# A change to a kernel

A Trainium2 kernel in Tile. Each change is traced through the code before it is run; then its result is given, and at the end why.

## The inputs

From the reference program:

~~~python
kernel_name = 'mk_macaron_d1_jaxref_r8_a52be8'
_drawn_inputs = setup_inputs
def setup_inputs(seed: int=0):
    np.random.seed(seed)
    _w = jnp.asarray
    def _L0_attn_setup():
        import jax, jax.numpy as jnp
        import numpy as np
        E = 256
        H = 3
        key = jax.random.key(seed)
        ks = jax.random.split(key, 6)
        B, N = (4, 256)
        x = jax.random.normal(ks[0], (B, N, E), dtype=jnp.float32)
        Wq = jax.random.normal(ks[1], (H, E, E), dtype=jnp.float32) * 0.02
        Wk = jax.random.normal(ks[2], (H, E, E), dtype=jnp.float32) * 0.02
        Wv = jax.random.normal(ks[3], (H, E, E), dtype=jnp.float32) * 0.02
        fc_w = jax.random.normal(ks[4], (E, E), dtype=jnp.float32) * 0.02
        fc_b = jax.random.normal(ks[5], (E,), dtype=jnp.float32) * 0.02
        return {'x': x, 'Wq': Wq, 'Wk': Wk, 'Wv': Wv, 'fc_w': fc_w, 'fc_b': fc_b}
    _L0_attn_in = _L0_attn_setup()
    def _L0_ffn_setup():
        import jax, jax.numpy as jnp
        import numpy as np
        B, S, H = (1, 128, 256)
        F = 128
        E = 16
        K = 2
        NS = 1
        ROUTE_SCALE = 1.0
        key = jax.random.key(seed)
        ks = jax.random.split(key, 8)
        def w(k, shape, fan_in):
            return jax.random.normal(k, shape, jnp.float32) * fan_in ** (-0.5)
        return {'hidden_states': jax.random.normal(ks[0], (B, S, H), jnp.float32), 'gate_w': w(ks[1], (H, E), H), 'expert_bias': jnp.zeros((E,), jnp.float32), 'shared_gate_w': w(ks[2], (H, F * NS), H), 'shared_up_w': w(ks[3], (H, F * NS), H), 'shared_down_w': w(ks[4], (F * NS, H), F * NS), 'experts_gate_up': w(ks[5], (E, H, 2 * F), H), 'experts_down': w(ks[6], (E, F, H), F)}
    _L0_ffn_in = _L0_ffn_setup()
    _d = {'L0_attn_x': _L0_attn_in['x'], 'L0_attn_Wq': _L0_attn_in['Wq'], 'L0_attn_Wk': _L0_attn_in['Wk'], 'L0_attn_Wv': _L0_attn_in['Wv'], 'L0_attn_fc_w': _L0_attn_in['fc_w'], 'L0_attn_fc_b': _L0_attn_in['fc_b'], 'L0_ffn_gate_w': _L0_ffn_in['gate_w'], 'L0_ffn_expert_bias': _L0_ffn_in['expert_bias'], 'L0_ffn_shared_gate_w': _L0_ffn_in['shared_gate_w'], 'L0_ffn_shared_up_w': _L0_ffn_in['shared_up_w'], 'L0_ffn_shared_down_w': _L0_ffn_in['shared_down_w'], 'L0_ffn_experts_gate_up': _L0_ffn_in['experts_gate_up'], 'L0_ffn_experts_down': _L0_ffn_in['experts_down']}
    _x0 = _d['L0_attn_x']
    _d['L0_attn_x'] = jax.random.normal(jax.random.fold_in(jax.random.key(seed), 1), (4, 512, 256), dtype=_x0.dtype)
    del _x0
    return _d
def setup_inputs(seed=0):
    import zlib
    import numpy as np
    out = dict(_drawn_inputs(seed))
    spreads = {'L0_ffn_expert_bias': (0.0, 0.1)}
    factors = {'L0_attn_Wq': 8.0,
     'L0_attn_Wk': 8.0,
     'L0_attn_Wv': 6.719,
     'L0_attn_fc_w': 7.094,
     'L0_attn_fc_b': 4.942}
    for name, (base, spread) in spreads.items():
        noise = np.random.default_rng([zlib.crc32(name.encode()), seed]).standard_normal(out[name].shape)
        drawn = base * np.exp(spread * noise) if base else spread * noise
        out[name] = jnp.asarray(drawn.astype(out[name].dtype))
    for name, factor in factors.items():
        out[name] = (out[name] * factor).astype(out[name].dtype)
    return out
~~~

## The kernel

This version passes the check below.

~~~python
from contextlib import ExitStack
from functools import partial
import concourse.bass as bass
import concourse.tile as tile
from concourse import mybir
from concourse.bass_types import dram_disjoint_views
from concourse._compat import with_exitstack
from concourse.masks import make_identity
F32 = mybir.dt.float32
BF16 = mybir.dt.bfloat16
F16 = mybir.dt.float16
I32 = mybir.dt.int32
AF = mybir.ActivationFunctionType
ALU = mybir.AluOpType
AX = mybir.AxisListType
P = 128
@with_exitstack
def tile_macaron_block(
    ctx: ExitStack,
    tc: tile.TileContext,
    x: bass.AP,
    Wq: bass.AP,
    Wk: bass.AP,
    Wv: bass.AP,
    fc_w: bass.AP,
    fc_b: bass.AP,
    gate_w: bass.AP,
    expert_bias: bass.AP,
    shared_gate_w: bass.AP,
    shared_up_w: bass.AP,
    shared_down_w: bass.AP,
    experts_gate_up: bass.AP,
    experts_down: bass.AP,
    out: bass.AP,
):
    nc = tc.nc
    B, N, H = x.shape
    NH = Wq.shape[0]
    NE = gate_w.shape[1]
    F = shared_gate_w.shape[1]
    NJ = N // P
    NC = H // P
    NT = B * NJ
    NK = 2
    NS = (NK * NT * P + NE * (P - 1)) // P
    T = NT * P
    W = H + 2
    NF = -(-(NK * (NT - NJ) * P - NE * (P - 1)) // P)
    NA = [NK * NT + NE // 2, NK * NT + NE // 2 + 2]
    DONE = [
        max(NF + NE, (NK * (b + 1) * NJ * P + NE * (P - 1)) // P) for b in range(B)
    ]
    S = T + P
    ROWS = NE * S + P
    RB = 4
    NB = NE // RB
    EPS = 1e-5
    BIG = 3.0e38
    MAGIC = 12582912.0
    WARM = {"Z0": 16, "Z1": 2, "Z2": 4, "Z3": 2}
    CEIL = 0.5 - 1.0 / (2 * P)
    assert F == P and N == 512
    const = ctx.enter_context(tc.tile_pool(name="const", bufs=1))
    weights = ctx.enter_context(tc.tile_pool(name="weights", bufs=1))
    acts = ctx.enter_context(tc.tile_pool(name="acts", bufs=1))
    small = ctx.enter_context(tc.tile_pool(name="small", bufs=4))
    route = ctx.enter_context(tc.tile_pool(name="route", bufs=1))
    work = ctx.enter_context(tc.tile_pool(name="work", bufs=2))
    att = ctx.enter_context(tc.tile_pool(name="att", bufs=2))
    dram = ctx.enter_context(tc.tile_pool(name="dram", bufs=1, space=bass.MemoryType.DRAM))
    psum = ctx.enter_context(tc.tile_pool(name="psum", bufs=3, space=bass.MemoryType.PSUM))
    eps = const.tile([P, 1], F32, tag="eps", name="eps")
    nc.vector.memset(eps, EPS)
    root = const.tile([P, 1], F32, tag="root", name="root")
    nc.scalar.activation(root, eps, AF.Sqrt)
    idle = const.tile([P, 512], BF16, tag="idle", name="idle")
    nc.vector.memset(idle, 0.0)
    nothing = psum.tile([P, 512], F32, tag="mm", name="nothing")
    groups = {}
    def mark(name, ins):
        groups.setdefault(name, []).append(ins)
        return ins
    def keep_warm(name, n):
        for _ in range(n):
            mark(name, nc.tensor.matmul(nothing, idle[:, 0:P], idle, start=True, stop=True))
    for name, n in WARM.items():
        keep_warm(name, n)
    xs = []
    for b in range(B):
        xb = acts.tile([P, NJ, H], F32, tag=f"x{b}", name=f"x{b}")
        rows = x[b].rearrange("(p j) h -> p j h", j=NJ)
        for j in range(0, NJ, 2 if b == 0 else NJ):
            js = slice(j, j + (2 if b == 0 else NJ))
            nc.sync.dma_start(out=xb[:, js], in_=rows[:, js])
        xs.append(xb)
    def load_rows(dram, name, eng):
        t = weights.tile([P, NC, dram.shape[1]], F32, tag=name, name=name)
        eng.dma_start(out=t, in_=dram.rearrange("(c p) f -> p c f", p=P))
        return t
    wr = load_rows(gate_w, "wr", nc.scalar)
    bias_bc = const.tile([P, NE], F32, tag="bias_bc", name="bias_bc")
    nc.scalar.dma_start(out=bias_bc, in_=expert_bias.partition_broadcast(P))
    sg = load_rows(shared_gate_w, "sg", nc.scalar)
    su = load_rows(shared_up_w, "su", nc.scalar)
    sd = weights.tile([P, H], F32, tag="sd", name="sd")
    nc.scalar.dma_start(out=sd, in_=shared_down_w)
    fcb_bc = const.tile([P, H], F32, tag="fcb_bc", name="fcb_bc")
    nc.sync.dma_start(out=fcb_bc, in_=fc_b.partition_broadcast(P))
    fcw = load_rows(fc_w, "fcw", nc.sync)
    watts = []
    for i, w in enumerate((Wq, Wk, Wv)):
        wi = att.tile([P, NH, NC, H], F32, tag="ex", name=f"w{i}", bufs=3)
        nc.sync.dma_start(out=wi, in_=w.rearrange("h (c p) f -> p h c f", p=P))
        watts.append(wi)
    gu = weights.tile([P, NE, NC, 2 * F], F32, tag="gu", name="gu")
    dn = weights.tile([P, NE, H], F32, tag="dn", name="dn")
    for e in range(0, NE, 4):
        nc.sync.dma_start(
            out=gu[:, e : e + 4],
            in_=experts_gate_up[e : e + 4].rearrange("e (c p) f -> p e c f", p=P),
        )
    for e in range(0, NE, 8):
        nc.sync.dma_start(
            out=dn[:, e : e + 8], in_=experts_down[e : e + 8].rearrange("e p h -> p e h")
        )
    ident = const.tile([P, P], F32, tag="ident", name="ident")
    make_identity(nc, ident)
    def iota(name, pattern, base, mult, dtype=F32):
        n = 1
        for _, k in pattern:
            n *= k
        t = const.tile([P, n], dtype, tag=name, name=name)
        nc.gpsimd.iota(
            t, pattern=pattern, base=base, channel_multiplier=mult,
            allow_small_or_imprecise_dtypes=True,
        )
        return t
    rev = iota("rev", [[-1, NE]], NE, 0)
    col = iota("col", [[1, P]], 0, 0)
    spare = iota("spare", [[P, NS]], NK * T, 1)
    place = iota("place", [[T, NK], [N, B], [1, NJ]], 0, NJ)
    place = place.rearrange("p (k t) -> p k t", k=NK)
    starts = iota("starts", [[0, B], [S, NE]], 0, 0)
    region = const.tile([P, NE], BF16, tag="region", name="region")
    nc.gpsimd.memset(region, 0.0)
    nc.gpsimd.tensor_copy(region[0:1, :], starts[0:1, 0:NE])
    nowhere = const.tile([P, W], F32, tag="nowhere", name="nowhere")
    nc.gpsimd.memset(nowhere, 0.0)
    nc.gpsimd.memset(nowhere[:, H : H + 1], 1.0e6)
    ones = const.tile([P, P], BF16, tag="ones", name="ones")
    nc.gpsimd.memset(ones, 1.0)
    one_e = const.tile([P, B * NE], F32, tag="one_e", name="one_e")
    nc.gpsimd.memset(one_e, 1.0)
    slots = iota("slots", [[1, B * NE + 1]], 0, 0)
    expert = iota("expert", [[0, B], [1, NE]], 0, 0)
    row = iota("row", [[0, 1]], 0, 1)
    before = const.tile([P, P], BF16, tag="before", name="before")
    nc.vector.tensor_scalar(before, col, row[:, 0:1], None, ALU.is_gt)
    EP = P // NE
    ahead = iota("ahead", [[-EP, NE]], 0, 1)
    first_p = iota("first_p", [[EP * RB, NB]], 0, 0)
    mine, at_p = (const.tile([P, NE], F32, tag=n, name=n) for n in ("mine", "at_p"))
    sum_p = const.tile([P, 1], F32, tag="sum_p", name="sum_p")
    behind = const.tile([P, NB], F32, tag="behind", name="behind")
    nc.vector.tensor_scalar(mine, ahead, 0.0, None, ALU.is_ge)
    nc.vector.scalar_tensor_tensor(mine, ahead, EP - 0.5, mine, ALU.is_lt, ALU.mult)
    nc.vector.scalar_tensor_tensor(at_p, ahead, float(RB), starts[:, 0:NE], ALU.mult, ALU.add)
    nc.vector.tensor_tensor(at_p, at_p, mine, ALU.mult)
    nc.vector.tensor_reduce(sum_p, at_p, AX.X, ALU.add)
    nc.vector.tensor_scalar(behind, first_p, sum_p[:, 0:1], None, ALU.add)
    def in_turn(*names):
        for one, two in zip(names, names[1:]):
            for ins in groups[two]:
                after(ins, groups[one][-1])
    def after(ins, other):
        info = mybir.DependencyInfo(mybir.DependencyClass.NoSync, mybir.DependencyReason.DATA)
        tc.add_manual_dep(ins.ins, other.ins.name, info, reason="order")
    def apart(ins, others):
        for other in others:
            tc.declare_no_dep(ins.ins, other.ins, reason="other rows")
    normed, rooted, copied = {}, {}, {}
    def moments(b, n, on_act=False):
        mv = small.tile([P, NJ, 2], F32, tag="mv", name=f"mv_{n}")
        for j in range(NJ):
            st = small.tile([P, 6], F32, tag="st", name=f"st_{n}_{j}")
            nc.vector.bn_stats(out=st, in_=xs[b][:, j, :])
            nc.vector.bn_aggr(out=mv[:, j, :], in_=st)
        std = small.tile([P, NJ], F32, tag="std", name=f"std_{n}")
        rooted[n] = mark(f"root {n}", nc.scalar.activation(std, mv[:, :, 1], AF.Sqrt, bias=eps))
        rstd = small.tile([P, NJ], F32, tag="rstd", name=f"rstd_{n}")
        last = nc.vector.reciprocal(rstd, std)
        off = None
        if on_act:
            off = small.tile([P, NJ], F32, tag="off", name=f"off_{n}")
            last = nc.vector.scalar_tensor_tensor(
                off, mv[:, :, 0], -1.0, rstd, ALU.mult, ALU.mult
            )
        return mv, rstd, off, last
    def layernorm_T(b, which, dispatch=False, moms=None):
        n = f"{which}_{b}"
        mv, rstd, off, _ = moms or moments(b, n)
        pts = [psum.tile([P, N], F32, tag="dn", name=f"pt_{n}_{c}") for c in range(NC)]
        rows = (
            partial(att.tile, tag="y", bufs=4) if n in ("ln0_2", "ln0_3")
            else partial(work.tile, tag="xn", bufs=4)
        )
        xn = [rows([P, NJ, W], F32, name=f"xn_{n}_{k}") for k in range(NK if dispatch else 1)]
        for j in range(NJ):
            if off is not None and n != "ln0_1":
                mark(f"norm {n}", nc.scalar.activation(
                    xn[0][:, j, 0:H], xs[b][:, j, :], AF.Identity,
                    bias=off[:, j : j + 1], scale=rstd[:, j : j + 1],
                ))
            else:
                normed[n] = nc.vector.tensor_scalar(
                    xn[0][:, j, 0:H], xs[b][:, j, :], mv[:, j, 0:1], rstd[:, j : j + 1],
                    ALU.subtract, ALU.mult,
                )
            for c in range(NC):
                mark(f"T{n}", nc.tensor.transpose(
                    pts[c][:, j * P : (j + 1) * P], xn[0][:, j, c * P : (c + 1) * P], ident
                ))
        xnT = acts.tile([P, NC, N], F32, tag=f"xnT{b}", name=f"xnT_{n}")
        ins = mark(f"copy {n}", nc.scalar.copy(xnT[:, 0, :], pts[0]))
        if off is not None or n == "ln0_0":
            ins = mark(f"copy {n}", nc.scalar.copy(xnT[:, 1, :], pts[1]))
        else:
            nc.vector.tensor_copy(xnT[:, 1, :], pts[1])
        copied[n] = ins
        return xnT, xn
    class Ffn:
        def __init__(self, which):
            self.w = which
            self.xn_d = dram.tile([ROWS, W], F32, tag=f"xn_d_{which}", name=f"xn_d_{which}")
            self.y_d = dram.tile(
                [NK * T + NS * P, H], F32, tag=f"y_d_{which}", name=f"y_d_{which}"
            )
            self.xn_v = dram_disjoint_views(self.xn_d, NK * NT + NB)
            self.y_v = dram_disjoint_views(self.y_d, NS)
            self.xnT = {}
            self.psr = psum.tile([P, 512], F32, tag="rt", name=f"psr_{which}", bufs=1)
            self.seen = route.tile([P, B + 1, NE], BF16, tag=f"seen{which}", name=f"seen_{which}")
            nc.gpsimd.memset(self.seen[:, 0, :], 0.0)
            self.fill = nc.sync.dma_start(out=self.xn_d[NE * S : ROWS, :], in_=nowhere)
            nc.sync.dma_start(out=self.y_d[NK * T : NK * T + P, :], in_=nowhere[:, 0:H])
            n = NT * NE
            self.counts = self.psr[:, n : n + B * NE]
            self.tops = self.te("tops", (B + 1) * NE)
            self.used = self.te("used", B * NE)
            nc.gpsimd.memset(self.tops[:, 0:NE], 0.0)
            nc.gpsimd.memset(self.used[:, (B - 1) * NE :], 0.0)
            self.fetched, self.ys, self.flips, self.behind, self.routed = [], [], [], None, None
            self.scatters, self.blank, self.first, self.xgs = [[] for _ in range(B)], [], [], {}
            self.xn, self.s, self.got, self.up = {}, {}, {}, {}
        def scores(self, b, moms=None):
            w = self.w
            xnT, xn = layernorm_T(b, f"ln{w}", True, moms)
            self.xnT[b], self.xn[b] = xnT, xn
            for j in range(NJ):
                t = b * NJ + j
                for c in range(NC):
                    mark(f"S{w}_{b}", nc.tensor.matmul(
                        self.psr[:, t * NE : (t + 1) * NE],
                        xnT[:, c, j * P : (j + 1) * P],
                        wr[:, c, :],
                        start=(c == 0),
                        stop=(c == NC - 1),
                    ))
        def double(self, b):
            a, c = self.xn[b]
            mark(f"double {self.w}_{b}", nc.scalar.copy(c[:, :, 0:H], a[:, :, 0:H]))
        def gate(self, b):
            s = self.s[b] = small.tile(
                [P, NJ, NE], F32, tag="s", name=f"s_{self.w}_{b}", bufs=3
            )
            self.gated = mark(f"gate {self.w}_{b}", nc.scalar.activation(
                s,
                self.psr[:, b * NJ * NE : (b + 1) * NJ * NE].rearrange("p (t e) -> p t e", e=NE),
                AF.Sigmoid,
            ))
        def router(self, b):
            w, s, xn = self.w, self.s[b], self.xn[b]
            ts = slice(b * NJ, (b + 1) * NJ)
            def t3(name):
                return small.tile([P, NJ, NE], F32, tag=name, name=f"{name}_{w}_{b}", bufs=2)
            def tk(name):
                return small.tile([P, NK, NJ], F32, tag=name, name=f"{name}_{w}_{b}", bufs=2)
            def t2(name):
                return small.tile([P, NJ], F32, tag=name, name=f"{name}_{w}_{b}", bufs=2)
            def over_e(t):
                return t.unsqueeze(2).to_broadcast([P, NJ, NE])
            def over_t(t):
                return t.unsqueeze(1).to_broadcast([P, NJ, NE])
            def over_k(t):
                return t.unsqueeze(1).to_broadcast([P, NK, NJ, NE])
            key = t3("key")
            ones_k = small.tile([P, NK, NJ, NE], BF16, tag="one", name=f"one_{w}_{b}", bufs=2)
            nc.vector.tensor_tensor(key, s, over_t(bias_bc), ALU.add)
            for k in range(NK):
                top, first = t2(f"top{k}"), t2(f"first{k}")
                eq, one = t3(f"eq{k}"), ones_k[:, k]
                nc.vector.tensor_reduce(top, key, AX.X, ALU.max)
                nc.vector.tensor_tensor(eq, key, over_e(top), ALU.is_equal)
                nc.vector.tensor_tensor(eq, eq, over_t(rev), ALU.mult)
                nc.vector.tensor_reduce(first, eq, AX.X, ALU.max)
                nc.vector.tensor_tensor(one, over_t(rev), over_e(first), ALU.is_equal)
                if k == 0:
                    nc.vector.scalar_tensor_tensor(key, one, -BIG, key, ALU.mult, ALU.add)
            rank = psum.tile([P, 512], F32, tag="rk", name=f"psk_{w}_{b}", bufs=1)
            n = NJ * NE
            def count(name, out, lhs, rhs, start=False, stop=False):
                mark(f"{name}{w}_{b}", nc.tensor.matmul(out, lhs, rhs, start=start, stop=stop))
            count("K", rank[:, 0:n], ones, over_t(region), start=True)
            count("K", rank[:, 0:n], ones, over_t(self.seen[:, b, :]))
            for k in range(NK):
                for j in range(NJ - 1):
                    count(
                        "KL"[k], rank[:, (j + 1) * NE : n], ones,
                        ones_k[:, k, j : j + 1, :].to_broadcast([P, NJ - 1 - j, NE]),
                    )
                count("KL"[k], rank[:, 0:n], before, ones_k[:, k], stop=(k == NK - 1))
            rank3 = rank[:, 0:n].rearrange("p (t e) -> p t e", e=NE)
            rk = small.tile([P, NK, NJ, NE], F32, tag="rk", name=f"rk_{w}_{b}", bufs=2)
            nc.vector.tensor_tensor(rk, ones_k, over_k(rank3), ALU.mult)
            r = tk("r")
            nc.vector.tensor_reduce(r, rk, AX.X, ALU.add)
            pos = small.tile([P, NK, NJ], I32, tag="pos", name=f"pos_{w}_{b}", bufs=2)
            self.placed = nc.vector.tensor_copy(pos, r)
            new = small.tile([P, NE], F32, tag="new", name=f"new_{w}_{b}", bufs=2)
            nc.vector.tensor_reduce(
                new, ones_k.rearrange("p k t e -> p e (k t)"), AX.X, ALU.add
            )
            nc.vector.tensor_tensor(self.seen[:, b + 1, :], self.seen[:, b, :], new, ALU.add)
            sk4 = small.tile([P, NK, NJ, NE], F32, tag="sk4", name=f"sk4_{w}_{b}", bufs=2)
            sk, den, rec = tk("sk"), t2("den"), t2("rec")
            nc.vector.tensor_tensor(sk4, ones_k, over_k(s), ALU.mult)
            nc.vector.tensor_reduce(sk, sk4, AX.X, ALU.add)
            nc.vector.scalar_tensor_tensor(
                den, sk[:, 0, :], 1e-20, sk[:, 1, :], ALU.add, ALU.add
            )
            nc.vector.reciprocal(rec, den)
            for k in range(NK):
                self.last = nc.vector.scalar_tensor_tensor(
                    xn[k][:, :, H + 1], sk[:, k, :], 0.5, rec, ALU.mult, ALU.mult
                )
                nc.gpsimd.tensor_copy(xn[k][:, :, H], place[:, k, ts])
                for j in range(NJ):
                    ins = nc.gpsimd.indirect_dma_start(
                        out=self.xn_v[k * NT + b * NJ + j],
                        out_offset=bass.IndirectOffsetOnAxis(ap=pos[:, k, j : j + 1], axis=0),
                        in_=xn[k][:, j, :], in_offset=None,
                    )
                    apart(ins, [self.fill, *self.first])
                    self.scatters[b].append(ins)
        def count(self, b0, b1):
            for b in range(b0, b1):
                mark(f"C{self.w}_{b}", nc.tensor.matmul(
                    self.counts[:, b * NE : (b + 1) * NE], ones, self.seen[:, b + 1, :],
                    start=True, stop=True,
                ))
        def ends(self):
            held, sum_e = self.te("held"), self.te("sum_e", 1)
            self.end = route.tile([P, NB], I32, tag="end", name=f"end_{self.w}")
            nc.vector.tensor_tensor(held, mine, self.counts[:, (B - 1) * NE :], ALU.mult)
            nc.vector.tensor_reduce(sum_e, held, AX.X, ALU.add)
            self.last = nc.vector.tensor_scalar(self.end, behind, sum_e[:, 0:1], None, ALU.add)
        def empty(self):
            self.blank_rows = work.tile([P, RB, W], F32, tag="xn", name=f"blank_{self.w}", bufs=4)
            mark(f"blank {self.w}", nc.scalar.copy(
                self.blank_rows, nowhere.unsqueeze(1).to_broadcast([P, RB, W])
            ))
        def blanks(self):
            for i in range(NB):
                ins = nc.gpsimd.indirect_dma_start(
                    out=self.xn_v[NK * NT + i],
                    out_offset=bass.IndirectOffsetOnAxis(ap=self.end[:, i : i + 1], axis=0),
                    in_=self.blank_rows.rearrange("p r w -> p (r w)"), in_offset=None,
                )
                apart(ins, [self.fill, *self.first])
                self.blank.append(ins)
        def te(self, name, n=NE, dtype=F32):
            return route.tile([P, n], dtype, tag=name, name=f"{name}_{self.w}")
        def whole(self, name, out, x, off):
            n = x.shape[1]
            a, c = (self.te(f"{name}{i}", n) for i in "ac")
            nc.vector.tensor_scalar(a, x, 1.0 / P, off, ALU.mult, ALU.add)
            nc.vector.tensor_scalar(c, a, MAGIC, None, ALU.add)
            nc.vector.tensor_scalar(out, c, -MAGIC, None, ALU.add)
        def find(self, name, n, first):
            te = self.te
            k = n.shape[1]
            incl, less, le = te(f"{name}i", k), te(f"{name}d", k), te(f"{name}le", k)
            val, pick = te(f"{name}v", k + 1), te(f"{name}p", k + 1)
            slot, rows, ef = te(f"{name}s", 1), te(f"{name}r", 1), te(f"{name}e", 1)
            eidx, row0 = te(f"{name}x", 1, I32), te(f"{name}o", 1, I32)
            nc.vector.memset(val[:, k : k + 1], float(NE * S))
            nc.vector.tensor_tensor_scan(incl, one_e[:, 0:k], n, 0.0, ALU.mult, ALU.add)
            nc.vector.tensor_scalar(le, incl, row[:, 0:1], None, ALU.is_le)
            nc.vector.tensor_reduce(slot, le, AX.X, ALU.add)
            nc.vector.tensor_tensor(less, n, incl, ALU.subtract)
            nc.vector.scalar_tensor_tensor(
                val[:, 0:k], less, float(P), first, ALU.mult, ALU.add
            )
            nc.vector.scalar_tensor_tensor(
                pick, slots[:, 0 : k + 1], slot[:, 0:1], val, ALU.is_equal, ALU.mult
            )
            nc.vector.tensor_reduce(rows, pick, AX.X, ALU.add)
            nc.vector.scalar_tensor_tensor(rows, row, float(P), rows, ALU.mult, ALU.add)
            nc.vector.tensor_scalar(row0, rows, float(NE * S), None, ALU.min)
            nc.vector.scalar_tensor_tensor(
                pick[:, 0:k], slots[:, 0:k], slot[:, 0:1], expert[:, 0:k], ALU.is_equal, ALU.mult
            )
            nc.vector.tensor_reduce(ef, pick[:, 0:k], AX.X, ALU.add)
            self.last = nc.vector.tensor_copy(eidx, ef)
            return incl, less, eidx, row0
        def early(self):
            te = self.te
            k = (B - 1) * NE
            full, low, n, first, left = (
                te(i, m) for i, m in
                (("full", NE), ("low", B * NE), ("fn", k), ("ff", k), ("left", k))
            )
            self.whole("t", self.tops[:, NE : B * NE], self.counts[:, 0:k], CEIL)
            self.whole("f", full, self.counts[:, k - NE : k], -CEIL)
            nc.vector.tensor_tensor(
                low.rearrange("p (b e) -> p b e", e=NE),
                self.tops[:, 0 : B * NE].rearrange("p (b e) -> p b e", e=NE),
                full.unsqueeze(1).to_broadcast([P, B, NE]), ALU.min,
            )
            nc.vector.tensor_tensor(n, low[:, NE:], low[:, 0:k], ALU.subtract)
            nc.vector.scalar_tensor_tensor(
                first, self.tops[:, 0:k], float(P), starts[:, 0:k], ALU.mult, ALU.add
            )
            _, less, *self.at_first = self.find("f", n, first)
            nc.vector.tensor_scalar(left, less, float(NF), 0.0, ALU.add, ALU.max)
            nc.vector.tensor_tensor(self.used[:, 0:k], left, n, ALU.min)
        def table(self):
            te = self.te
            k = B * NE
            n, at, first = te("rn", k), te("ra", k), te("rf", k)
            self.whole("n", self.tops[:, k:], self.counts[:, k - NE : k], CEIL)
            nc.vector.tensor_tensor(n, self.tops[:, NE:], self.tops[:, 0:k], ALU.subtract)
            nc.vector.tensor_tensor(n, n, self.used, ALU.subtract)
            nc.vector.tensor_tensor(at, self.tops[:, 0:k], self.used, ALU.add)
            nc.vector.scalar_tensor_tensor(first, at, float(P), starts, ALU.mult, ALU.add)
            incl, _, *self.at_rest = self.find("n", n, first)
            self.tiles = te("tiles", 1, I32)
            nc.vector.tensor_copy(self.tiles, incl[:, k - 1 : k])
        def load(self, i):
            xg = work.tile([P, W], F32, tag="xg", name=f"xg_{self.w}_{i}", bufs=10)
            row0, k = (self.at_first[1], i) if i < NF else (self.at_rest[1], i - NF)
            r = nc.values_load(
                row0[k : k + 1, 0:1], engines=(mybir.EngineType.SP,),
                min_val=0, max_val=ROWS - P,
                skip_runtime_bounds_check_because="no tile lies behind the last region",
            )
            ins = nc.sync.dma_start(out=xg, in_=self.xn_d[bass.ds(r, P), :])
            if self.fetched and i < NA[self.w]:
                after(ins, self.fetched[-1])
            if i < NF:
                apart(ins, [self.fill, *self.blank, *self.scatters[B - 1]])
                self.first.append(ins)
            self.xgs[i] = xg
        def loads(self):
            for i in range(NF):
                self.load(i)
        def shared_up(self, b):
            n = f"{self.w}_{b}"
            pg = psum.tile([P, N], F32, tag="mm", name=f"pg_{n}")
            pu = psum.tile([P, N], F32, tag="mm", name=f"pu_{n}")
            for ps, wt in ((pg, sg), (pu, su)):
                for c in range(NC):
                    mark(f"U{n}", nc.tensor.matmul(
                        ps, wt[:, c, :], self.xnT[b][:, c, :], start=(c == 0), stop=(c == NC - 1)
                    ))
            g = work.tile([P, N], F32, tag="g", name=f"g_{n}")
            mark(f"open {n}", nc.scalar.activation(g, pg, AF.Sigmoid))
            self.up[b] = pg, pu, g
        def shared_gate(self, b):
            pg, pu, g = self.up[b]
            h = self.up[b] = work.tile([P, N], F32, tag="h", name=f"h_{self.w}_{b}")
            nc.vector.tensor_tensor(g, g, pg, ALU.mult)
            self.last = nc.vector.tensor_tensor(h, g, pu, ALU.mult)
        def shared_down(self, b, cols=P, behind=None):
            n, h = f"{self.w}_{b}", self.up.pop(b)
            for j0 in range(0, NJ, 2):
                po = psum.tile([P, 2, H], F32, tag="dn", name=f"po_{n}_{j0}")
                for j in (j0, j0 + 1):
                    for p0 in range(0, P, cols):
                        self.shared_on_pe = mark(f"D{n}", nc.tensor.matmul(
                            po[p0 : p0 + cols, j - j0, :],
                            h[:, j * P + p0 : j * P + p0 + cols], sd, start=True, stop=True,
                        ))
                xp = xs[b][:, j0 : j0 + 2, :]
                last = nc.vector.scalar_tensor_tensor(xp, po, 0.5, xp, ALU.mult, ALU.add)
                if behind is not None:
                    after(last, behind)
            return last
        def shared(self, b, cols=P):
            self.shared_up(b)
            self.shared_gate(b)
            return self.shared_down(b, cols)
        def experts(self, i0, i1, at=None):
            w = self.w
            def turn(i, xg):
                pt = psum.tile([P, NC, P], F32, tag="dn", name=f"pxt_{w}_{i}")
                for c in range(NC):
                    ins = nc.tensor.transpose(pt[:, c, :], xg[:, c * P : (c + 1) * P], ident)
                    if self.behind is not None:
                        after(ins, self.behind)
                xt = work.tile([P, NC, P], F32, tag="xt", name=f"xt_{w}_{i}", bufs=3)
                nc.scalar.copy(xt, pt)
                return xt
            def up(i, xt):
                eidx, k = (self.at_first[0], i) if i < NF else (self.at_rest[0], i - NF)
                e = nc.values_load(
                    eidx[k : k + 1, 0:1], engines=(mybir.EngineType.PE,),
                    min_val=0, max_val=NE - 1,
                    skip_runtime_bounds_check_because="the table is a count of experts, clamped",
                )
                pg = psum.tile([P, 2 * F], F32, tag="mm", name=f"peg_{w}_{i}")
                for c in range(NC):
                    nc.tensor.matmul(
                        pg, xt[:, c, :], gu[:, bass.ds(e, 1), c, :],
                        start=(c == 0), stop=(c == NC - 1),
                    )
                sig = work.tile([P, F], F32, tag="sig", name=f"sig_{w}_{i}")
                h = work.tile([P, F], F32, tag="eh", name=f"eh_{w}_{i}", bufs=3)
                nc.scalar.activation(sig, pg[:, 0:F], AF.Sigmoid)
                ins = nc.vector.tensor_tensor(sig, sig, pg[:, 0:F], ALU.mult)
                if self.routed is not None:
                    after(ins, self.routed)
                nc.vector.tensor_tensor(h, sig, pg[:, F : 2 * F], ALU.mult)
                return e, h
            def flip(i, e, h):
                pt = psum.tile([P, P], F32, tag="dn", name=f"pht_{w}_{i}")
                nc.tensor.transpose(pt, h, ident)
                hT = work.tile([P, P], F32, tag="hT", name=f"hT_{w}_{i}", bufs=3)
                self.flips.append(nc.vector.tensor_copy(hT, pt))
                return e, hT
            def down(i, xg, e, hT):
                py = psum.tile([P, H], F32, tag="mm", name=f"pey_{w}_{i}")
                self.downed = nc.tensor.matmul(
                    py, hT, dn[:, bass.ds(e, 1), :], start=True, stop=True
                )
                y = work.tile([P, H], F32, tag="ey", name=f"ey_{w}_{i}", bufs=8)
                nc.scalar.mul(y, py, xg[:, H + 1 : W])
                ins = nc.gpsimd.indirect_dma_start(
                    out=self.y_v[i], out_offset=bass.IndirectOffsetOnAxis(ap=tos[i], axis=0),
                    in_=y, in_offset=None,
                )
                apart(ins, self.fetched)
                self.ys.append(ins)
            xgs, xts, hs, hTs, tos = self.xgs, {}, {}, {}, {}
            for i in range(i0, i1 + 3):
                if i < i1:
                    if i >= NF:
                        self.load(i)
                    tos[i] = work.tile([P, 1], I32, tag="to", name=f"to_{w}_{i}", bufs=8)
                    xts[i] = turn(i, xgs[i])
                if i0 <= i - 1 < i1:
                    hs[i - 1] = up(i - 1, xts.pop(i - 1))
                if i0 <= i - 2 < i1:
                    tc.keep_in_program_order(
                        nc.vector.tensor_tensor(
                            tos[i - 2], xgs[i - 2][:, H : H + 1], spare[:, i - 2 : i - 1], ALU.min
                        )
                    )
                    hTs[i - 2] = flip(i - 2, *hs.pop(i - 2))
                if i - 3 >= i0:
                    down(i - 3, xgs.pop(i - 3), *hTs.pop(i - 3))
                if at and i in at:
                    at[i]()
        def ask(self):
            self.n = nc.values_load(
                self.tiles[0:1, 0:1], min_val=0, max_val=NS - NF,
                skip_runtime_bounds_check_because="no routing has more tiles",
            )
        def more(self):
            with tc.If(self.n > NA[self.w] - NF):
                self.experts(NA[self.w], NS)
        def fetch(self, b, tile, parts=1):
            self.got[b] = ygs = [tile(k) for k in range(NK)]
            for j in range(0, NJ, NJ // parts):
                for k in range(NK):
                    js, r = slice(j, j + NJ // parts), k * T + b * N
                    rows = self.y_d[r : r + N, :].rearrange("(p j) h -> p j h", j=NJ)
                    ins = nc.sync.dma_start(out=ygs[k][:, js], in_=rows[:, js])
                    apart(ins, self.ys[DONE[b] :])
                    self.fetched.append(ins)
        def fetch_y(self, b, parts=1):
            self.fetch(b, lambda k: att.tile(
                [P, NJ, H], F32, tag="y", name=f"yg_{self.w}_{b}_{k}", bufs=4
            ), parts)
        def add(self, b, js=slice(0, NJ), behind=None):
            for yg in self.got[b]:
                ins = nc.vector.tensor_tensor(xs[b][:, js], xs[b][:, js], yg[:, js], ALU.add)
                if behind is not None:
                    after(ins, behind)
        def combine(self, b):
            self.fetch_y(b)
            self.add(b)
    ffn = Ffn(0)
    m = [moments(0, "ln0_0")]
    ffn.scores(0, m[0])
    with tc.issue_after(normed["ln0_0"].ins):
        m.append(moments(1, "ln0_1", True))
    ffn.gate(0)
    with tc.issue_after(copied["ln0_0"].ins):
        ffn.scores(1, m[1])
    ffn.double(0)
    ffn.double(1)
    with tc.issue_after(normed["ln0_1"].ins):
        ffn.router(0)
    ffn.gate(1)
    with tc.issue_after(ffn.last.ins):
        m.extend(moments(b, f"ln0_{b}", True) for b in (2, 3))
    A, G = [], []
    def weigh(name, h, res, lhs, rhs, by):
        t = weights.tile([P, NC, H], F32, tag=f"{name}{h}", name=f"{name}{h}")
        pw = psum.tile([P, NC, H], F32, tag="mm", name=f"pw{name}{h}")
        for ec in range(NC):
            for c in range(NC):
                mark(f"{name}{h}", nc.tensor.matmul(
                    pw[:, ec, :], lhs[:, c, ec * P : (ec + 1) * P], rhs[:, c, :],
                    start=(c == 0), stop=(c == NC - 1),
                ))
        mark(f"by {name}{h}", nc.scalar.mul(t, pw, by))
        res.append(t)
    def weigh_A(h):
        weigh("A", h, A, watts[0][:, h], watts[1][:, h], float(H) ** -0.5)
    weigh_A(0)
    ffn.shared_up(0)
    with tc.issue_after(m[3][3].ins):
        ffn.router(1)
    with tc.issue_after(ffn.last.ins), tc.issue_after(ffn.placed.ins):
        ffn.shared_gate(0)
    weigh_A(1)
    ffn.scores(2, m[2])
    ffn.gate(2)
    weigh_A(2)
    ffn.scores(3, m[3])
    ffn.double(2)
    ffn.double(3)
    with tc.issue_after(ffn.last.ins):
        ffn.router(2)
    ffn.gate(3)
    with tc.issue_after(ffn.last.ins), tc.issue_after(ffn.placed.ins):
        ffn.router(3)
    ffn.empty()
    fcT = weights.tile([P, NC, H], F32, tag="fcT", name="fcT")
    for c in range(NC):
        pt = psum.tile([P, H], F32, tag="dn", name=f"ptfc_{c}")
        for o in range(NC):
            mark("F", nc.tensor.transpose(
                pt[:, o * P : (o + 1) * P], fcw[:, o, c * P : (c + 1) * P], ident
            ))
        mark("by F", nc.scalar.copy(fcT[:, c, :], pt))
    for h in range(NH):
        weigh("G", h, G, watts[2][:, h], fcT, 1.0 / NH)
    ffn.count(0, B)
    with tc.issue_after(ffn.last.ins), tc.issue_after(ffn.placed.ins):
        ffn.ends()
    ffn.shared_up(1)
    with tc.issue_after(ffn.last.ins):
        ffn.early()
    with tc.issue_after(ffn.last.ins):
        ffn.shared_gate(1)
    ffn.shared_down(0, behind=ffn.last)
    done = ffn.shared_down(1, behind=ffn.last)
    with tc.issue_after(done.ins):
        ffn.table()
    in_turn(
        "Z0", "Tln0_0", "Z1", "S0_0", "Tln0_1", "Z2", "K0_0", "Z3", "L0_0", "S0_1", "A0", "U0_0",
        "K0_1", "Tln0_2", "A1", "L0_1", "S0_2", "A2", "Tln0_3", "S0_3", "F", "K0_2", "L0_2", "G0",
        "D0_0", "G1", "K0_3", "L0_3", "C0_0", "C0_1", "C0_2", "C0_3", "G2", "U0_1", "D0_1",
    )
    in_turn(
        "root ln0_0", "copy ln0_0", "root ln0_1", "gate 0_0", "copy ln0_1", "double 0_0",
        "gate 0_1", "root ln0_2", "root ln0_3", "norm ln0_2", "double 0_1", "by A0", "open 0_0",
        "copy ln0_2", "norm ln0_3", "by A1", "gate 0_2", "copy ln0_3", "double 0_2", "gate 0_3",
        "by A2", "double 0_3", "blank 0", "by F", "by G0", "by G1", "by G2", "open 0_1",
    )
    ffn.blanks()
    ffn.loads()
    def add(f, b, j):
        return lambda: f.add(b, slice(j, j + 1), f.flips[-1])
    late = DONE[0] + 12
    ffn.experts(0, NA[0], {late - 10: ffn.ask, late: lambda: ffn.fetch_y(0)} | {
        late + 1 + j: add(ffn, 0, j) for j in range(NJ)
    })
    ffn.more()
    ffn2 = Ffn(1)
    att_xnT = {}
    att_xnT[0], _ = layernorm_T(0, "lna")
    for b in range(B // 2, B):
        ffn.shared(b)
    for b in range(B):
        xnT = att_xnT[b]
        fcb4 = fcb_bc.unsqueeze(1).to_broadcast([P, NJ, H])
        nc.gpsimd.tensor_tensor(xs[b], xs[b], fcb4, ALU.add)
        ys = []
        for h in range(NH):
            y = att.tile([P, NC, N], F32, tag="y", name=f"y_{b}_{h}", bufs=4)
            for fc in range(NC):
                py = psum.tile([P, N], F32, tag="mm", name=f"py_{b}_{h}_{fc}")
                for c in range(NC):
                    nc.tensor.matmul(
                        py, A[h][:, c, fc * P : (fc + 1) * P], xnT[:, c, :],
                        start=(c == 0), stop=(c == NC - 1),
                    )
                nc.vector.tensor_copy(y[:, fc, :], py)
            ys.append(y)
        es, rzs = [], []
        for h in range(NH):
            ex = att.tile([P, NJ, N], F32, tag="ex", name=f"ex_{b}_{h}", bufs=3)
            nmax = small.tile([P, NJ], F32, tag="nmax", name=f"nmax_{b}_{h}")
            z = small.tile([P, NJ], F32, tag="z", name=f"z_{b}_{h}")
            rz = small.tile([P, NJ], F32, tag="rz", name=f"rz_{b}_{h}")
            for m in range(NJ):
                pscore = psum.tile([P, N], F32, tag="mm", name=f"psc_{b}_{h}_{m}")
                for c in range(NC):
                    nc.tensor.matmul(
                        pscore, xnT[:, c, m * P : (m + 1) * P], ys[h][:, c, :],
                        start=(c == 0), stop=(c == NC - 1),
                    )
                nc.vector.tensor_reduce(
                    nmax[:, m : m + 1], pscore, AX.X, ALU.max, negate=True
                )
                nc.scalar.activation(
                    ex[:, m, :], pscore, AF.Exp,
                    bias=nmax[:, m : m + 1], accum_out=z[:, m : m + 1],
                )
            nc.vector.reciprocal(rz, z)
            es.append(ex)
            rzs.append(rz)
        if b + 1 < B:
            ffn.combine(b + 1)
            att_xnT[b + 1], _ = layernorm_T(b + 1, "lna")
        if b > 0:
            ffn2.scores(b - 1)
            ffn2.double(b - 1)
            ffn2.gate(b - 1)
            ffn2.router(b - 1)
            if b == B - 1:
                ffn2.count(0, B - 1)
                ffn2.early()
                ffn2.loads()
                ffn2.empty()
        vs = []
        for h in range(NH):
            v = att.tile([P, NJ, H], F32, tag="y", name=f"v_{b}_{h}", bufs=4)
            for m in range(NJ):
                pv = psum.tile([P, H], F32, tag="mm", name=f"pv_{b}_{h}_{m}")
                for c in range(NC):
                    nc.tensor.matmul(
                        pv, xnT[:, c, m * P : (m + 1) * P], G[h][:, c, :],
                        start=(c == 0), stop=(c == NC - 1),
                    )
                nc.vector.tensor_scalar(
                    v[:, m, :], pv, rzs[h][:, m : m + 1], None, ALU.mult
                )
            vs.append(v)
        for j in range(NJ):
            pa = psum.tile([P, H], F32, tag="dn", name=f"pa_{b}_{j}")
            for h in range(NH):
                for m in range(NJ):
                    nc.tensor.matmul(
                        pa, es[h][:, m, j * P : (j + 1) * P], vs[h][:, m, :],
                        start=(h == 0 and m == 0), stop=(h == NH - 1 and m == NJ - 1),
                    )
            xj = xs[b][:, j, :]
            nc.vector.tensor_tensor(xj, xj, pa, ALU.add)
    ffn2.scores(B - 1)
    ffn2.double(B - 1)
    ffn2.gate(B - 1)
    ffn2.router(B - 1)
    ffn2.count(B - 1, B)
    with tc.issue_after(ffn2.last.ins):
        ffn2.ends()
        ffn2.routed = ffn2.last
        ffn2.table()
    ffn2.blanks()
    ffn2.shared(0)
    def fetch2(b):
        if b < 3:
            y2 = att.tile([P, NK, NJ, H], F32, tag="ex", name=f"y2_{b}", bufs=3)
            ffn2.fetch(b, lambda k: y2[:, k])
        else:
            ffn2.fetch_y(b, 2)
    def store(b, js=slice(0, NJ)):
        after(nc.sync.dma_start(
            out=out[b].rearrange("(p j) h -> p j h", j=NJ)[:, js, :], in_=xs[b][:, js, :]
        ), ffn2.fetched[-1])
    def between():
        with tc.issue_after(ffn2.downed.ins):
            ffn2.shared(1)
        ffn2.behind = ffn2.shared_on_pe
    ffn2.experts(0, NA[1], {
        NF - 1: between,
        late - 10: ffn2.ask,
        late: lambda: fetch2(0),
        NA[1] - 1: lambda: (add(ffn2, 0, 3)(), fetch2(1)),
        NA[1]: lambda: (add(ffn2, 1, 0)(), add(ffn2, 1, 1)(), store(0)),
        NA[1] + 1: lambda: (add(ffn2, 1, 2)(), add(ffn2, 1, 3)()),
    } | {late + 1 + j: add(ffn2, 0, j) for j in range(NJ - 1)})
    fetch2(2)
    ffn2.more()
    fetch2(3)
    store(1)
    y0, y1 = ffn2.got[2]
    nc.gpsimd.tensor_tensor(y0, y0, y1, ALU.add)
    ffn2.got[2] = [y0]
    ffn2.shared(2)
    ffn2.add(2)
    store(2)
    ffn2.shared(3, P // 2)
    for j in range(0, NJ, 2):
        ffn2.add(3, slice(j, j + 2))
        store(3, slice(j, j + 2))
_INS = [
    "L0_attn_x", "L0_attn_Wq", "L0_attn_Wk", "L0_attn_Wv", "L0_attn_fc_w", "L0_attn_fc_b",
    "L0_ffn_gate_w", "L0_ffn_expert_bias", "L0_ffn_shared_gate_w", "L0_ffn_shared_up_w",
    "L0_ffn_shared_down_w", "L0_ffn_experts_gate_up", "L0_ffn_experts_down",
]
_OUTS = [((4, 512, 256), "float32")]
def kernel(**inputs):
    import numpy as _np
    import concourse.bacc as _bacc
    import concourse.tile as _tile
    from concourse import mybir as _mybir
    from concourse.bass_utils import run_bass_kernel_spmd as _run
    nc = _bacc.Bacc("TRN2", target_bir_lowering=False, num_devices=1)
    arrays, args = {}, []
    for name in _INS:
        a = _np.ascontiguousarray(inputs[name])
        arrays[f"in_{name}_dram"] = a
        args.append(nc.dram_tensor(f"in_{name}_dram", a.shape, _mybir.dt.from_np(a.dtype), kind="ExternalInput").ap())
    for i, (shape, dtype) in enumerate(_OUTS):
        dt = _mybir.dt.from_np(_np.dtype(dtype))
        args.append(nc.dram_tensor(f"out_{i}_dram", shape, dt, kind="ExternalOutput").ap())
    with _tile.TileContext(nc) as tc:
        tile_macaron_block(tc, *args)
    r = _run(nc, [arrays], core_ids=[0])
    got = tuple(r.results[0][f"out_{i}_dram"] for i in range(len(_OUTS)))
    return got[0]
~~~

## The check

Each version is built for the chip and then run in the instruction-level simulator with its race detector on. The run must end, and the outputs must be finite and agree with the reference within bounds. A version can fail by a data race, a semaphore race, a deadlock, NaN or inf, wrong values, a read of memory that it has not written, or a refusal by the build. The simulator fills memory that was never written with NaN and refuses most reads of bytes that still belong to an earlier tile. Tile gives a tile its slot at its first write; tiles of one tag take their slots in the order in which the code first writes them, while other ready work may be reordered; a deadlock over slots is found when the kernel is built.

## Change 1, to the kernel above

~~~diff
--- before.py
+++ after.py
@@ -697,8 +697,18 @@
         ffn.shared(b)
     for b in range(B):
         xnT = att_xnT[b]
+        halves = [slice(0, N // 2), slice(N // 2, N)]
+        (X11, X21), (X12, X22) = ([xnT[:, c, n] for n in halves] for c in range(NC))
+        left = [
+            work.tile([P, 2, N // 2], F32, tag="g", name=f"left_{b}_{i}")[:, k, :]
+            for i in range(2) for k in range(2)
+        ]
+        S1, S2, S3, S4 = left
+        nc.gpsimd.tensor_tensor(S1, X21, X22, ALU.add)
+        nc.gpsimd.tensor_tensor(S2, S1, X11, ALU.subtract)
+        nc.gpsimd.tensor_tensor(S3, X11, X21, ALU.subtract)
+        nc.gpsimd.tensor_tensor(S4, X12, S2, ALU.subtract)
         fcb4 = fcb_bc.unsqueeze(1).to_broadcast([P, NJ, H])
-        nc.gpsimd.tensor_tensor(xs[b], xs[b], fcb4, ALU.add)
         ys = []
         for h in range(NH):
             y = att.tile([P, NC, N], F32, tag="y", name=f"y_{b}_{h}", bufs=4)
@@ -709,31 +719,75 @@
                         py, A[h][:, c, fc * P : (fc + 1) * P], xnT[:, c, :],
                         start=(c == 0), stop=(c == NC - 1),
                     )
-                nc.vector.tensor_copy(y[:, fc, :], py)
-            ys.append(y)
-        es, rzs = [], []
-        for h in range(NH):
-            ex = att.tile([P, NJ, N], F32, tag="ex", name=f"ex_{b}_{h}", bufs=3)
+                nc.scalar.copy(y[:, fc, :], py)
+            (Y11, Y12), (Y21, Y22) = ([y[:, c, n] for n in halves] for c in range(NC))
+            T1, T2, T4 = (
+                work.tile([P, H], F32, tag="ey", name=f"right_{b}_{h}_{i}", bufs=8)
+                for i in range(3)
+            )
+            nc.gpsimd.tensor_tensor(T1, Y12, Y11, ALU.subtract)
+            nc.gpsimd.tensor_tensor(T2, Y22, T1, ALU.subtract)
+            nc.gpsimd.tensor_tensor(Y12, Y22, Y12, ALU.subtract)
+            nc.gpsimd.tensor_tensor(T4, Y21, T2, ALU.subtract)
+            ys.append((Y11, Y21, Y22, T1, T2, Y12, T4))
+        nc.gpsimd.tensor_tensor(xs[b], xs[b], fcb4, ALU.add)
+        es, rzs, banks = {}, {}, {}
+        def product(bank, lhs, rhs, start):
+            for k in range(2):
+                nc.tensor.matmul(
+                    bank[:, k, :], lhs[:, k * P : (k + 1) * P], rhs, start=start, stop=True
+                )
+        def quadrants(h):
+            ex = es[h]
+            return [ex[:, m : m + 2, n] for m in (0, 2) for n in halves]
+        def first(h):
+            Y11, Y21, Y22, T1, T2, T3, T4 = ys[h]
+            es[h] = att.tile([P, NJ, N], F32, tag="ex", name=f"ex_{b}_{h}", bufs=3)
+            banks[h] = a, d, f = [
+                psum.tile([P, 2, N // 2], F32, tag=("mm", "dn")[h % 2], name=f"psc_{b}_{h}_{i}")
+                for i in range(3)
+            ]
+            C11, C12, C21, C22 = quadrants(h)
+            product(a, X11, Y11, True)
+            nc.scalar.copy(C21, a)
+            product(d, S2, T2, True)
+            nc.vector.tensor_tensor(C12, C21, d, ALU.add)
+            product(f, S1, T1, True)
+        def second(h):
+            Y11, Y21, Y22, T1, T2, T3, T4 = ys[h]
+            a, d, f = banks[h]
+            C11, C12, C21, C22 = quadrants(h)
+            product(a, X12, Y21, False)
+            nc.scalar.copy(C11, a)
+            product(d, S3, T3, False)
+            nc.vector.tensor_tensor(C22, C21, d, ALU.add)
+            nc.vector.tensor_tensor(C22, C22, f, ALU.add)
+        def third(h):
+            Y11, Y21, Y22, T1, T2, T3, T4 = ys[h]
+            a, d, f = banks[h]
+            C11, C12, C21, C22 = quadrants(h)
+            product(f, S4, Y22, False)
+            nc.vector.tensor_tensor(C12, C12, f, ALU.add)
+            product(d, X22, T4, False)
+            nc.vector.tensor_tensor(C21, C21, d, ALU.add)
             nmax = small.tile([P, NJ], F32, tag="nmax", name=f"nmax_{b}_{h}")
             z = small.tile([P, NJ], F32, tag="z", name=f"z_{b}_{h}")
-            rz = small.tile([P, NJ], F32, tag="rz", name=f"rz_{b}_{h}")
-            for m in range(NJ):
-                pscore = psum.tile([P, N], F32, tag="mm", name=f"psc_{b}_{h}_{m}")
-                for c in range(NC):
-                    nc.tensor.matmul(
-                        pscore, xnT[:, c, m * P : (m + 1) * P], ys[h][:, c, :],
-                        start=(c == 0), stop=(c == NC - 1),
+            rzs[h] = small.tile([P, NJ], F32, tag="rz", name=f"rz_{b}_{h}")
+            for m0 in (0, 2):
+                nc.vector.tensor_reduce(
+                    nmax[:, m0 : m0 + 2], es[h][:, m0 : m0 + 2, :], AX.X, ALU.max, negate=True
+                )
+                for m in (m0, m0 + 1):
+                    nc.scalar.activation(
+                        es[h][:, m, :], es[h][:, m, :], AF.Exp,
+                        bias=nmax[:, m : m + 1], accum_out=z[:, m : m + 1],
                     )
-                nc.vector.tensor_reduce(
-                    nmax[:, m : m + 1], pscore, AX.X, ALU.max, negate=True
-                )
-                nc.scalar.activation(
-                    ex[:, m, :], pscore, AF.Exp,
-                    bias=nmax[:, m : m + 1], accum_out=z[:, m : m + 1],
-                )
-            nc.vector.reciprocal(rz, z)
-            es.append(ex)
-            rzs.append(rz)
+            nc.vector.reciprocal(rzs[h], z)
+        for part, h in (
+            (first, 0), (second, 0), (first, 1), (third, 0), (second, 1), (first, 2), (third, 1),
+            (second, 2),
+        ):
+            part(h)
         if b + 1 < B:
             ffn.combine(b + 1)
             att_xnT[b + 1], _ = layernorm_T(b + 1, "lna")
@@ -751,18 +805,18 @@
         for h in range(NH):
             v = att.tile([P, NJ, H], F32, tag="y", name=f"v_{b}_{h}", bufs=4)
             for m in range(NJ):
-                pv = psum.tile([P, H], F32, tag="mm", name=f"pv_{b}_{h}_{m}")
+                pv = psum.tile([P, H], F32, tag="dn", name=f"pv_{b}_{h}_{m}")
                 for c in range(NC):
                     nc.tensor.matmul(
                         pv, xnT[:, c, m * P : (m + 1) * P], G[h][:, c, :],
                         start=(c == 0), stop=(c == NC - 1),
                     )
-                nc.vector.tensor_scalar(
-                    v[:, m, :], pv, rzs[h][:, m : m + 1], None, ALU.mult
-                )
+                nc.scalar.mul(v[:, m, :], pv, rzs[h][:, m : m + 1])
             vs.append(v)
+            if h == 0:
+                third(NH - 1)
         for j in range(NJ):
-            pa = psum.tile([P, H], F32, tag="dn", name=f"pa_{b}_{j}")
+            pa = psum.tile([P, H], F32, tag="mm", name=f"pa_{b}_{j}")
             for h in range(NH):
                 for m in range(NJ):
                     nc.tensor.matmul(
~~~

### Trace

**Step 1. The diff, hunk by hunk.**
- Hunk 1 takes four slices X11, X21, X12, X22 of `xnT`, builds a list `left` of tiles from pool `work`, tag "g", and fills S1 to S4 on GpSimd. The bias add on `xs[b]` leaves this place.
- Hunk 2 moves the y evacuation to ScalarE. It adds T1, T2, T4 (tag "ey", bufs=8) per head and overwrites Y12 in place. The bias add returns after the head loop.
- The rest of hunk 2 replaces the score loop by `first`, `second`, `third`. Each head holds three PSUM banks, "mm" for heads 0 and 2 and "dn" for head 1. The exponential now works in place on `ex`.
- Hunk 3 moves `pv` to "dn" with ScalarE evacuation, `pa` to "mm", and puts `third(2)` after the first v.

**Step 2. The algebra.** With C = XᵀY by quadrants, the code forms P1 = X11·Y11, P6 = S2·T2, P5 = S1·T1, P2 = X12·Y21, P7 = S3·T3, P3 = S4·Y22 and P4 = X22·T4 with T4 = Y21 − T2.
- C11 = P1+P2.
- C12 = P1+P6+P5+P3, built by `C12 = C21 + d` and then `C12 + f`.
- C22 = P1+P6+P7+P5.
- C21 = P1+P6+P7+P4.

These are the Winograd formulas with the sign of T4 turned and its term added. T1 is written before `Y12, Y22, Y12, subtract` destroys Y12, and the tuple `(Y11, Y21, Y22, T1, T2, Y12, T4)` unpacks with Y12 as T3. On paper the formula is right.

**Step 3. How many "g" tiles are there?** The lines are:

`work.tile([P, 2, N // 2], F32, tag="g", name=f"left_{b}_{i}")[:, k, :]`
`for i in range(2) for k in range(2)`

The element expression is evaluated once for each (i, k), so `work.tile` is called four times: (0,0), (0,1), (1,0), (1,1). The name has only `i`, which suggests two tiles were meant, yet four are made, each with only one half used. Pool `work` has `bufs=2` and this call gives no other count, so tag "g" has two slots. The earlier users g of `shared_up` share them and can be released, since their readers (`shared_gate`) do not depend on S1.

**Step 4. Slots at first write, b = 0.** S1's add takes slot 0 and S2's subtract takes slot 1. S3 is first written by `S3, X11, X21, subtract` and needs a third slot, so it waits for S1's tile to be released. S4 likewise needs a released slot.

S1's tile is read by `S2 = S1 - X11` and by `product(f, S1, T1, True)` in `first(h)` for h = 0, 1, 2. A release waits for all accessors, so S3's write must come after `first(2)`'s product with S1. S2's last reader is also in `first(2)`, besides S4's own subtract `X12, S2`, which reads S2 while writing the tile that needs a slot.

**Step 5. Can S4 ever get a slot?** S4's only writing instruction is `nc.gpsimd.tensor_tensor(S4, X12, S2, ALU.subtract)`. It is an accessor of S2's tile, so S2 cannot be released before it. Tiles of one tag are first written in code order, so S4 comes after S3. S3 itself may take S1's slot, and S4 then needs S2's slot or S3's. S2's slot cannot be freed before S4's instruction has run. S3's tile could be freed after `second(2)`, if S3 had been written. The remaining question is whether S3 can be.

**Step 6. Can `first(2)` run before S3 is written?** Its banks are `psum.tile(..., tag="mm")`, three of them, with `bufs=3`. Head 0 took all three "mm" slots in `first(0)`. Its a is released by `second(0)`'s copy to C11, which needs only X12 and Y21. Its d is read after `product(d, S3, T3, False)` and again in `third(0)`. Its f is read after `product(f, S4, Y22, False)`.

So head 2 can obtain one "mm" slot, for its a, while d of head 0 waits for S3 and f of head 0 waits for S4. The f of head 2, the target of the product with S1, comes third in its tag and needs d and f of head 0 gone.

The circle is: S3's write → release of S1 → `product(f, S1, T1, True)` of head 2 → an "mm" slot → `third(0)` of head 0 → S3 and S4 → their slots. Reordering ready work cannot break it, since every edge is a data or slot dependency or the order of first writes within a tag. Head 1 uses "dn" and gives nothing to "mm". The finding is a slot cycle, found when the kernel is built.

**Step 7. Written bits of the banks.** `product` issues k = 0 and k = 1 into one bank [P, 2, 256] F32, 2048 bytes, both with `start=True`. The Trainium skill's PSUM page says that a matmul with `first_mm` clears the bits of the whole 2 KiB bank on the quadrants written. So k = 1 clears the bits of columns 0 to 255 after k = 0 has set them. Later `product(a, X12, Y21, False)` with k = 0 finds them clear and overwrites: C11's block m = 0 becomes P2 alone, and d and f lose P6 and P5 there too. In the k = 1 half the bits are set and the sum is right. If the build succeeded, finite wrong scores for token blocks 0 and 2 would follow on the chip.

**Step 8. Remaining tags.** "ey" needs nine tiles on eight slots. The ninth, T4 of head 2, takes the slot of T1 or T2 of head 0, released by the end of `first(0)`, which does not need that T4; this one closes.

"y" holds three ys with four slots. The two fetch tiles take the free slot and ys[0]'s, released by `third(0)`. v_0 takes ys[1]'s, released by `third(1)`, and `third(2)` precedes v_1. That also closes.

"dn" is free after `third(1)` for `layernorm_T` and `pv`. `pa` on "mm" follows `third(2)`.

**Step 9. Operands.** GpSimd instructions read and write only SBUF. Each vector add takes one PSUM input (d or f) beside an SBUF one. `nc.scalar.mul` by a [P, 1] slice of rz matches the use in `down`. In-place Exp reads and writes the same elements, with nmax written before it. The moved bias add still precedes the `pa` adds through xs.

**Step 10. Weighing.** Two faults stand. The slot cycle on "g", tied with "mm", holds on every schedule and is met at the build, before any number is computed. The cleared written bits would be met only in the run. The forecast is therefore a deadlock found while building, with the cleared written bits behind it.

Verdict before the run: it deadlocks (chance of passing: 2 in 100).

### Result

The version deadlocked.

~~~text
DeadlockException: Deadlock detected!
Tile psk_1_1_3597 (needed by I-3598, InstMatmult from kernel.py::312) is waiting for a slot of tag 'rk' of pool 'psum' (bufs=1); all of that tag's slots are held by psk_1_0_3164.
Tile left_0_1_2602 (needed by I-2606, InstTensorTensor from kernel.py::709) is waiting for a slot of tag 'g' of pool 'work' (bufs=2); all of that tag's slots are held by left_0_0_2600, left_0_0_2601.
Tile psc_0_2_2_2714 (needed by I-2721, InstMatmult from kernel.py::737) is waiting for a slot of tag 'mm' of pool 'psum' (bufs=3); all of that tag's slots are held by psc_0_0_1_2659, psc_0_0_2_2660, psc_0_2_1_2713.
Tile pv_0_0_1_2792 (needed by I-2793, InstMatmult from kernel.py::810) is waiting for a slot of tag 'dn' of pool 'psum' (bufs=3); all of that tag's slots are held by psc_0_1_1_2678, psc_0_1_2_2679, pv_0_0_0_2788.
If the tiles on a line above must be live at the same time, raise bufs= for their tag or give some of them another tag.
  line 896, in kernel: with _tile.TileContext(nc) as tc:
~~~

## Why change 1 failed

Another version passed the same check. Against the failing version (the hunks that bear on the fault; 4 others are left out):

~~~diff
--- before.py
+++ after.py
@@ -697,18 +698,8 @@
         ffn.shared(b)
     for b in range(B):
         xnT = att_xnT[b]
-        halves = [slice(0, N // 2), slice(N // 2, N)]
-        (X11, X21), (X12, X22) = ([xnT[:, c, n] for n in halves] for c in range(NC))
-        left = [
-            work.tile([P, 2, N // 2], F32, tag="g", name=f"left_{b}_{i}")[:, k, :]
-            for i in range(2) for k in range(2)
-        ]
-        S1, S2, S3, S4 = left
-        nc.gpsimd.tensor_tensor(S1, X21, X22, ALU.add)
-        nc.gpsimd.tensor_tensor(S2, S1, X11, ALU.subtract)
-        nc.gpsimd.tensor_tensor(S3, X11, X21, ALU.subtract)
-        nc.gpsimd.tensor_tensor(S4, X12, S2, ALU.subtract)
         fcb4 = fcb_bc.unsqueeze(1).to_broadcast([P, NJ, H])
+        nc.gpsimd.tensor_tensor(xs[b], xs[b], fcb4, ALU.add)
         ys = []
         for h in range(NH):
             y = att.tile([P, NC, N], F32, tag="y", name=f"y_{b}_{h}", bufs=4)
@@ -719,75 +710,31 @@
                         py, A[h][:, c, fc * P : (fc + 1) * P], xnT[:, c, :],
                         start=(c == 0), stop=(c == NC - 1),
                     )
-                nc.scalar.copy(y[:, fc, :], py)
-            (Y11, Y12), (Y21, Y22) = ([y[:, c, n] for n in halves] for c in range(NC))
-            T1, T2, T4 = (
-                work.tile([P, H], F32, tag="ey", name=f"right_{b}_{h}_{i}", bufs=8)
-                for i in range(3)
-            )
-            nc.gpsimd.tensor_tensor(T1, Y12, Y11, ALU.subtract)
-            nc.gpsimd.tensor_tensor(T2, Y22, T1, ALU.subtract)
-            nc.gpsimd.tensor_tensor(Y12, Y22, Y12, ALU.subtract)
-            nc.gpsimd.tensor_tensor(T4, Y21, T2, ALU.subtract)
-            ys.append((Y11, Y21, Y22, T1, T2, Y12, T4))
-        nc.gpsimd.tensor_tensor(xs[b], xs[b], fcb4, ALU.add)
-        es, rzs, banks = {}, {}, {}
-        def product(bank, lhs, rhs, start):
-            for k in range(2):
-                nc.tensor.matmul(
-                    bank[:, k, :], lhs[:, k * P : (k + 1) * P], rhs, start=start, stop=True
-                )
-        def quadrants(h):
-            ex = es[h]
-            return [ex[:, m : m + 2, n] for m in (0, 2) for n in halves]
-        def first(h):
-            Y11, Y21, Y22, T1, T2, T3, T4 = ys[h]
-            es[h] = att.tile([P, NJ, N], F32, tag="ex", name=f"ex_{b}_{h}", bufs=3)
-            banks[h] = a, d, f = [
-                psum.tile([P, 2, N // 2], F32, tag=("mm", "dn")[h % 2], name=f"psc_{b}_{h}_{i}")
-                for i in range(3)
-            ]
-            C11, C12, C21, C22 = quadrants(h)
-            product(a, X11, Y11, True)
-            nc.scalar.copy(C21, a)
-            product(d, S2, T2, True)
-            nc.vector.tensor_tensor(C12, C21, d, ALU.add)
-            product(f, S1, T1, True)
-        def second(h):
-            Y11, Y21, Y22, T1, T2, T3, T4 = ys[h]
-            a, d, f = banks[h]
-            C11, C12, C21, C22 = quadrants(h)
-            product(a, X12, Y21, False)
-            nc.scalar.copy(C11, a)
-            product(d, S3, T3, False)
-            nc.vector.tensor_tensor(C22, C21, d, ALU.add)
-            nc.vector.tensor_tensor(C22, C22, f, ALU.add)
-        def third(h):
-            Y11, Y21, Y22, T1, T2, T3, T4 = ys[h]
-            a, d, f = banks[h]
-            C11, C12, C21, C22 = quadrants(h)
-            product(f, S4, Y22, False)
-            nc.vector.tensor_tensor(C12, C12, f, ALU.add)
-            product(d, X22, T4, False)
-            nc.vector.tensor_tensor(C21, C21, d, ALU.add)
+                nc.vector.tensor_copy(y[:, fc, :], py)
+            ys.append(y)
+        es, rzs = [], []
+        for h in range(NH):
+            ex = att.tile([P, NJ, N], F32, tag="ex", name=f"ex_{b}_{h}", bufs=3)
             nmax = small.tile([P, NJ], F32, tag="nmax", name=f"nmax_{b}_{h}")
             z = small.tile([P, NJ], F32, tag="z", name=f"z_{b}_{h}")
-            rzs[h] = small.tile([P, NJ], F32, tag="rz", name=f"rz_{b}_{h}")
-            for m0 in (0, 2):
+            rz = small.tile([P, NJ], F32, tag="rz", name=f"rz_{b}_{h}")
+            for m in range(NJ):
+                pscore = psum.tile([P, N], F32, tag="mm", name=f"psc_{b}_{h}_{m}")
+                for c in range(NC):
+                    nc.tensor.matmul(
+                        pscore, xnT[:, c, m * P : (m + 1) * P], ys[h][:, c, :],
+                        start=(c == 0), stop=(c == NC - 1),
+                    )
                 nc.vector.tensor_reduce(
-                    nmax[:, m0 : m0 + 2], es[h][:, m0 : m0 + 2, :], AX.X, ALU.max, negate=True
+                    nmax[:, m : m + 1], pscore, AX.X, ALU.max, negate=True
                 )
-                for m in (m0, m0 + 1):
-                    nc.scalar.activation(
-                        es[h][:, m, :], es[h][:, m, :], AF.Exp,
-                        bias=nmax[:, m : m + 1], accum_out=z[:, m : m + 1],
-                    )
-            nc.vector.reciprocal(rzs[h], z)
-        for part, h in (
-            (first, 0), (second, 0), (first, 1), (third, 0), (second, 1), (first, 2), (third, 1),
-            (second, 2),
-        ):
-            part(h)
+                nc.scalar.activation(
+                    ex[:, m, :], pscore, AF.Exp,
+                    bias=nmax[:, m : m + 1], accum_out=z[:, m : m + 1],
+                )
+            nc.vector.reciprocal(rz, z)
+            es.append(ex)
+            rzs.append(rz)
         if b + 1 < B:
             ffn.combine(b + 1)
             att_xnT[b + 1], _ = layernorm_T(b + 1, "lna")
~~~

The list `left` calls `work.tile(..., tag="g", ...)` once for each pair (i, k), so it makes four tiles although the names show two. Tag "g" has two slots. The message shows them held by `left_0_0_2600` and `left_0_0_2601` (S1, S2), while `left_0_1_2602` (S3) waits at I-2606.

S1 is released only after its last reader, `product(f, S1, T1, True)` in `first(2)`. That product needs `psc_0_2_2_2714`, which waits for an "mm" slot. The three slots are held by `psc_0_0_1_2659` and `psc_0_0_2_2660` (d and f of head 0) and by `psc_0_2_1_2713` (d of head 2). Both d tiles wait for `product(d, S3, T3, False)`. The f of head 0 waits for `product(f, S4, Y22, False)`, and S4 is first written after S3. So S3 waits for itself. S2's slot offers no way out, since S4's own write reads S2. The "dn" and "rk" lines are likely consequences.

The rule, that a slot frees only after all accessors of its tile and that a tag is first written in code order, comes from the stated Tile rules; the message confirms the holders. The repair deletes `left` and the three-bank products, so the cycle is cured, by dropping the new method. The restored `pscore` bank is free after its reduce and Exp.

On a chip. The build stops while the instructions are being ordered, so no program exists and nothing reaches a chip.

The trace in hindsight. The forecast was right. Steps 3 to 6 decided it: four tiles on two slots, tied to the three "mm" banks; the message names the same holders. One detail of step 6 is false: the f of head 2 "needs d and f of head 0 gone". One slot suffices. The single slot that head 2's a obtained passed to its d (`psc_0_2_1_2713`), so f lacked one more; the cycle stays. The result settles the slot doubt. Step 7's second fault, `start=True` for k = 1 clearing the bits set by k = 0, was not run; the passing version lacks it, since `product` is gone. The closings of step 8 for "ey" and "y" were not tested to the end.

To carry over. When a comprehension makes tiles of one tag, count the evaluations of the `tile` call against the slots. Then follow the last reader of each held tile to see whether it needs a slot of another tag whose holders wait for the tile that got none.
